# Double-buffering the three-way bf16 split of the Q/K projections by half-sequence, with one store semaphore per half

A Trainium2 kernel in raw Bass, reviewed for correctness before it was run.

## The reference

~~~python
import numpy as np
import jax
import jax.numpy as jnp
def _softmax(x, axis=-1):
    return jax.nn.softmax(x, axis=axis)
def _gelu(x):
    return jax.nn.gelu(x, approximate=True)
def _silu(x):
    return jax.nn.silu(x)
def _sigmoid(x):
    return jax.nn.sigmoid(x)
def _layernorm(x, axis=-1, eps=1e-05):
    m = jnp.mean(x, axis=axis, keepdims=True)
    v = jnp.var(x, axis=axis, keepdims=True)
    return (x - m) / jnp.sqrt(v + eps)
def _scatter_add(tgt, idx, src, axis=0):
    return tgt.at[idx].add(src)
def _segment_sum(src, seg, n):
    return jax.ops.segment_sum(src, seg, n)
kernel_name = 'mk_macaron_d1_jaxref_r4_257eb4'
def setup_inputs(seed: int=0):
    np.random.seed(seed)
    _w = jnp.asarray
    def _L0_attn_setup():
        import jax, jax.numpy as jnp
        import numpy as np
        MASK_VAL = -1000000000.0
        D_MODEL = 256
        N_HEADS = 16
        key = jax.random.key(seed)
        ks = jax.random.split(key, 7)
        b, n, d = (2, 512, D_MODEL)
        def xavier(k, shape):
            fan_in, fan_out = (shape[1], shape[0])
            lim = float(np.sqrt(6.0 / (fan_in + fan_out)))
            return jax.random.uniform(k, shape, jnp.float32, -lim, lim)
        return {'x': jax.random.normal(ks[0], (b, n, d), jnp.float32), 'Wq': xavier(ks[1], (d, d)), 'bq': jnp.zeros((d,), jnp.float32), 'Wkv': xavier(ks[2], (2 * d, d)), 'bkv': jnp.zeros((2 * d,), jnp.float32), 'Wo': xavier(ks[3], (d, d)), 'bo': jnp.zeros((d,), jnp.float32)}
    _L0_attn_in = _L0_attn_setup()
    def _L0_ffn_setup():
        import jax, jax.numpy as jnp
        import numpy as np
        CAPACITY_FACTOR = 1.25
        key = jax.random.key(seed)
        ks = jax.random.split(key, 6)
        B, S, H, E = (4, 1024, 256, 8)
        scale = 1.0 / np.sqrt(H)
        return {'tokens': jax.random.normal(ks[0], (B, S, H), dtype=jnp.float32), 'gate_w': jax.random.normal(ks[1], (E, H), dtype=jnp.float32) * scale, 'w1': jax.random.normal(ks[2], (E, H, H), dtype=jnp.float32) * scale, 'b1': jax.random.normal(ks[3], (E, H), dtype=jnp.float32) * 0.01, 'w2': jax.random.normal(ks[4], (E, H, H), dtype=jnp.float32) * scale, 'b2': jax.random.normal(ks[5], (E, H), dtype=jnp.float32) * 0.01}
    _L0_ffn_in = _L0_ffn_setup()
    _d = {'L0_attn_x': _L0_attn_in['x'], 'L0_attn_Wq': _L0_attn_in['Wq'], 'L0_attn_bq': _L0_attn_in['bq'], 'L0_attn_Wkv': _L0_attn_in['Wkv'], 'L0_attn_bkv': _L0_attn_in['bkv'], 'L0_attn_Wo': _L0_attn_in['Wo'], 'L0_attn_bo': _L0_attn_in['bo'], 'L0_ffn_gate_w': _L0_ffn_in['gate_w'], 'L0_ffn_w1': _L0_ffn_in['w1'], 'L0_ffn_b1': _L0_ffn_in['b1'], 'L0_ffn_w2': _L0_ffn_in['w2'], 'L0_ffn_b2': _L0_ffn_in['b2']}
    _x0 = _d['L0_attn_x']
    _d['L0_attn_x'] = jax.random.normal(jax.random.fold_in(jax.random.key(seed), 1), (8, 1024, 256), dtype=_x0.dtype)
    del _x0
    return _d
def reference(L0_attn_x, L0_attn_Wq, L0_attn_bq, L0_attn_Wkv, L0_attn_bkv, L0_attn_Wo, L0_attn_bo, L0_ffn_gate_w, L0_ffn_w1, L0_ffn_b1, L0_ffn_w2, L0_ffn_b2):
    def _L0_attn_ref(x, Wq, bq, Wkv, bkv, Wo, bo):
        import jax, jax.numpy as jnp
        import numpy as np
        MASK_VAL = -1000000000.0
        D_MODEL = 256
        N_HEADS = 16
        b, n, d = x.shape
        h = N_HEADS
        hd = d // h
        scale = hd ** (-0.5)
        q = x @ Wq.T + bq
        kv = x @ Wkv.T + bkv
        k, v = jnp.split(kv, 2, axis=-1)
        def to_heads(t):
            return t.reshape(b, n, h, hd).transpose(0, 2, 1, 3)
        q, k, v = (to_heads(q), to_heads(k), to_heads(v))
        dots = jnp.einsum('bhid,bhjd->bhij', q * scale, k)
        causal = jnp.triu(jnp.ones((n, n), bool), k=1)
        dots = jnp.where(causal, MASK_VAL, dots)
        attn = jax.nn.softmax(dots, axis=-1)
        out = jnp.einsum('bhij,bhjd->bhid', attn, v)
        out = out.transpose(0, 2, 1, 3).reshape(b, n, d)
        return out @ Wo.T + bo
    def _L0_ffn_ref(tokens, gate_w, w1, b1, w2, b2):
        import jax, jax.numpy as jnp
        import numpy as np
        CAPACITY_FACTOR = 1.25
        B, S, H = tokens.shape
        E = gate_w.shape[0]
        N = B * S
        cap = int(CAPACITY_FACTOR * N / E)
        x = tokens.reshape(N, H)
        probs = jax.nn.softmax(x @ gate_w.T, axis=-1)
        top2_w, top2_idx = jax.lax.top_k(probs, 2)
        a_e = top2_idx.reshape(-1)
        a_w = top2_w.reshape(-1)
        tok_id = jnp.arange(2 * N) // 2
        counts = jnp.bincount(a_e, length=E)
        keep = counts <= cap
        valid = keep[a_e]
        onehot = jax.nn.one_hot(a_e, E, dtype=jnp.int32)
        pos = jnp.take_along_axis(jnp.cumsum(onehot, axis=0) - 1, a_e[:, None], axis=1)[:, 0]
        p = jnp.where(valid, jnp.minimum(pos, cap - 1), cap)
        x_a = x[tok_id]
        buf = jnp.zeros((E, cap + 1, H), dtype=x.dtype).at[a_e, p].set(x_a)
        h = jax.nn.silu(jnp.einsum('ech,efh->ecf', buf, w1) + b1[:, None, :])
        y = jnp.einsum('ecf,egf->ecg', h, w2) + b2[:, None, :]
        contrib = y[a_e, p] * (a_w * valid.astype(x.dtype))[:, None]
        out = contrib.reshape(N, 2, H).sum(axis=1)
        return out.reshape(B, S, H)
    x = L0_attn_x
    x = x + 0.5 * _L0_ffn_ref(_layernorm(x, axis=-1), L0_ffn_gate_w, L0_ffn_w1, L0_ffn_b1, L0_ffn_w2, L0_ffn_b2)
    x = x + _L0_attn_ref(_layernorm(x, axis=-1), L0_attn_Wq, L0_attn_bq, L0_attn_Wkv, L0_attn_bkv, L0_attn_Wo, L0_attn_bo)
    x = x + 0.5 * _L0_ffn_ref(_layernorm(x, axis=-1), L0_ffn_gate_w, L0_ffn_w1, L0_ffn_b1, L0_ffn_w2, L0_ffn_b2)
    return x
_drawn_inputs = setup_inputs
def setup_inputs(seed=0):
    import zlib
    import numpy as np
    out = dict(_drawn_inputs(seed))
    spreads = {'L0_attn_bq': (0.0, 0.8), 'L0_attn_bkv': (0.0, 0.1), 'L0_attn_bo': (0.0, 0.1)}
    factors = {}
    for name, (base, spread) in spreads.items():
        noise = np.random.default_rng([zlib.crc32(name.encode()), seed]).standard_normal(out[name].shape)
        drawn = base * np.exp(spread * noise) if base else spread * noise
        out[name] = jnp.asarray(drawn.astype(out[name].dtype))
    for name, factor in factors.items():
        out[name] = (out[name] * factor).astype(out[name].dtype)
    return out
~~~

## The kernel before

This version passed the check below.

Parts that the change does not touch are left out, as marked.

~~~python
import concourse.bass as bass
from concourse import mybir
from contextlib import ExitStack
FP32 = mybir.dt.float32
BF16 = mybir.dt.bfloat16
INT32 = mybir.dt.int32
ALU = mybir.AluOpType
ACT = mybir.ActivationFunctionType
AX = mybir.AxisListType
ADD_REDUCE = bass.bass_isa.ReduceOp.add
B, S, D = 8, 1024, 256
H, HD = 16, 16
HG, NG = 4, 4
P = 128
TB = S // P
NT = B * TB
DC = D // P
CW = 512
CT = CW // P
NCH = B * S // CW
E = 8
CAP = int(1.25 * B * S / E)
EPS = 1e-5
KROWS = 6 * HD
MROWS = 3
VW = HD + 1
BIG = 3.0e38
NU = 48
NGRP = NU // HG
Q_PARTS = (0, 1, 2, 0, 1, 0)
K_PARTS = (0, 0, 0, 1, 1, 2)
STACK_DMAS = 12
# ... lines 33 to 44 left out
MAX_UNITS = max_units()
def step_plan(hg, prev, nxt):
# ... lines 47 to 49 left out
    def norm_jobs(kind, c, g):
# ... lines 51 to 53 left out
        put(g + 1, 0, ("lnaggr", kind, c))
    def project(hq, g):
        for c in range(2):
            put(g + 2 * c, 2, ("use", "qk", hq, c))
# ... lines 58 to 112 left out
    for g in range(NGRP):
        for h in range(HG):
            plan.append(("st", g, h))
            for _ in range((2, 1)[h % 2] if maxima and g < 8 else 0):
                plan.append(("s", u))
                u += 1
# ... lines 119 to 127 left out
def prologue_plan():
    plan = []
    for c in range(2):
        plan += [(3, "lnstat", "x", c, t) for t in range(CT)] + [(3, "lnaggr", "x", c)]
        plan += [(3, "lnnorm", "x", c, t) for t in range(CT)]
        plan += [(3, "use", "xt", c, j) for j in range(2)]
    for hq in range(3):
        for c in range(2):
            plan += [(3, "use", "qk", hq, c), (3, "q2", hq, c), (3, "q3", hq, c)]
        if hq == 0:
            plan += [(3, "s", u) for u in range(NU)]
            plan += [(3, "mfin",), (3, "use", "mtr"), (3, "mdma",)]
# ... lines 140 to 162 left out
SECTIONS, COUNTS_AFTER = make_sections()
def walk(eng, handle):
    for plan, times, b0, start in SECTIONS:
# ... lines 166 to 176 left out
        if times == 1:
            events(b0)
        else:
            with eng.Fori(b0, b0 + times) as b:
                events(b)
def wait(eng, sem, value):
    if not isinstance(value, int) or value > 0:
        eng.wait_ge(sem, value)
def program(nc, x, wqk_t, wv_t, wo_t, bqk, bv, bo, gate_t, w1_t, b1, w2_t, b2, out):
    with ExitStack() as ctx:
        ctx.enter_context(nc.allow_non_contiguous_dma(reason="biases and gate columns"))
        def sb(name, shape, dt=FP32):
            return ctx.enter_context(nc.sbuf_tensor(name, shape, dt))
        def pb(name):
            return ctx.enter_context(nc.psum_tensor(name, [P, CW], FP32))
        def sem(name):
            return ctx.enter_context(nc.semaphore(name))
        x_all = sb("x_all", [P, NT, D])
        w_qk = sb("w_qk", [P, DC, NG, P])
        w_v = sb("w_v", [P, DC, D])
        w_o = sb("w_o", [P, DC, D])
        w_gate = sb("w_gate", [P, DC, 32])
        qk_bias = sb("qk_bias", [P, NG])
        qk_scale = sb("qk_scale", [P, 1])
        v_bias = sb("v_bias", [P, DC])
        bo_row = sb("bo_row", [P, 1, D])
        ident = sb("ident", [P, P])
        ident16 = sb("ident16", [P, P], BF16)
        causal = sb("causal", [P, CW], BF16)
        neg_half = sb("neg_half", [P, CT])
        stats = sb("stats", [P, CT, 6])
        mean_var = sb("mean_var", [P, CT, 2])
        rstd = sb("rstd", [P, CT])
        xn = sb("xn", [P, CT, D])
        x_t = sb("x_t", [P, DC, S])
        xg_t = sb("xg_t", [P, DC, CW])
        qk32 = sb("qk32", [P, CW])
        rest = sb("rest", [P, CW])
        parts = sb("parts", [P, 3, CW], BF16)
        q_stack = sb("q_stack", [P, NG, HG, S], BF16)
        k_stack = sb("k_stack", [P, NG, HG, S], BF16)
        v_aug = sb("v_aug", [P, TB, H, VW])
        probs = sb("probs", [P, 2, HG, CW])
        o_raw = sb("o_raw", [P, S])
        sum_inv = sb("sum_inv", [P, CT * HG, 1])
        o_tok = sb("o_tok", [P, TB, D])
        o_t = sb("o_t", [P, DC, 2 * P])
        max_diag = sb("max_diag", [P, HG, TB])
        max_full = sb("max_full", [P, HG, CT])
        max_rest = sb("max_rest", [P, HG, TB])
        max_parts = sb("max_parts", [P, HG, MROWS, TB], BF16)
        max_t = sb("max_t", [HG * MROWS * TB, P], BF16)
        lg_t = sb("lg_t", [P, P])
        logits = sb("logits", [P, NT, E])
        rank = sb("rank", [P, 1, E])
        top = sb("top", [P, NT, 1])
        best = sb("best", [P, NT, 1])
        counts = sb("counts", [P, E])
        total = sb("total", [P, E])
        kept = sb("kept", [P, 1, E])
        any_kept = sb("any_kept", [P, 1])
        flag = sb("flag", [P, 1], INT32)
        chosen, work, left = (probs[:, 0, i, :].rearrange("p (t e) -> p t e", e=E) for i in range(3))
        moe_space = q_stack[:, :, :, :].rearrange("p g h s -> p (g h s)").bitcast(FP32)
        w1_e = moe_space[:, 0:512].rearrange("p (c f) -> p c f", c=DC)
        w2_e = moe_space[:, 512:1024].rearrange("p (c f) -> p c f", c=DC)
        b2_e = moe_space[:, 1024:1280].rearrange("p (t f) -> p t f", t=1)
        b1_e = moe_space[:, 1280:1282]
        hidden = moe_space[:, 2048:3072].rearrange("p (c t) -> p c t", c=DC)
        hidden_e = moe_space[:, 3072:4096].rearrange("p (c t) -> p c t", c=DC)
        y_e = moe_space[:, 4096:5120].rearrange("p (t f) -> p t f", t=CT)
        st_bank = [pb(f"st{i}") for i in range(3)]
        s_bank = [pb(f"s{i}") for i in range(3)]
        o_bank = pb("o_bank")
        misc = pb("misc")
        misc16 = misc[:, :].bitcast(BF16)
        part_dram = nc.dram_tensor("part_dram", [NG, 3, P, S], BF16, kind="Internal").ap()
        weights_in = sem("weights_in")
        consts_ready = sem("consts_ready")
        consts_step = sem("consts_step")
        x_in = [sem(f"x_in{i}") for i in range(4)]
        misc_full = sem("misc_full")
        misc_free = sem("misc_free")
        stats_ready = sem("stats_ready")
        rstd_ready = sem("rstd_ready")
        xn_ready = sem("xn_ready")
        rest_ready = sem("rest_ready")
        part2_ready = sem("part2_ready")
        part3_ready = sem("part3_ready")
        parts_out = sem("parts_out")
        stack_in = [sem(f"stack_in{i}") for i in range(NG)]
        st_full = sem("st_full")
        exp_done = sem("exp_done")
        sel_done = sem("sel_done")
        pv_done = sem("pv_done")
        o_out = sem("o_out")
        s_full = sem("s_full")
        max_done = sem("max_done")
        mparts_ready = sem("mparts_ready")
        max_in = [sem(f"max_in{i}") for i in range(NG)]
        bo_added = sem("bo_added")
        out_written = sem("out_written")
        counted = sem("counted")
        totalled = sem("totalled")
        flag_ready = sem("flag_ready")
        baton = [sem(f"baton{i}") for i in range(2)]
        moe_weights_in = [sem(f"moe_weights_in{i}") for i in range(2)]
        wait_passed = {name: sem(f"wait_passed_{name}") for name in ("sync", "gpsimd", "vector")}
        WEIGHT_DMAS = 7
        CONSTS = 2
        MIDDLE = B - 2
        STACK_IN, MAX_IN = 16 * STACK_DMAS, 16 * HG
        GATE_TURNS, CHUNK_TURNS, EXPERT_TURNS = 3, 5, 5
        TURNS = CHUNK_TURNS + E * EXPERT_TURNS
        def lin(b, k, c):
            return b * k + c
        def passed(eng, name):
            eng.sem_inc(wait_passed[name], 1)
        def x_tiles(t0, n):
# ... lines 296 to 298 left out
        def vector_stats(t, tile):
            nc.vector.bn_stats(stats[:, t, :], x_tiles(tile, 1)[:, 0, :])
        def vector_aggregate(eng):
            eng.drain()
            for t in range(CT):
                last = nc.vector.bn_aggr(mean_var[:, t, :], stats[:, t, :])
            return last
        def vector_normalise(t, tile):
            return nc.vector.tensor_scalar(xn[:, t, :], x_tiles(tile, 1)[:, 0, :], mean_var[:, t, 0:1],
                                           rstd[:, t:t + 1], ALU.subtract, ALU.mult)
        def pool_rstd(eng, fenced, value):
            nc.gpsimd.tensor_scalar_add(rstd[:, :], mean_var[:, :, 1], EPS).then_inc(fenced, 1)
            eng.wait_ge(fenced, value)
            return nc.gpsimd.tensor_tensor(rstd[:, :], rstd[:, :], neg_half[:, :], ALU.pow)
        rstd_sum = sem("rstd_sum")
        moe_rstd_sum = [sem(f"moe_rstd_sum{i}") for i in range(2)]
        def tensor_gate_logits():
# ... lines 316 to 319 left out
            return last
        def tensor_transpose_tiles(dst, src, t0):
            for dc in range(DC):
                for t in range(2):
                    i = 2 * dc + t
                    last = nc.tensor.transpose(dst[:, i * P:(i + 1) * P],
                                               src[:, t0 + t, dc * P:(dc + 1) * P], ident[:, :])
            return last
# ... lines 328 to 349 left out
        block = ctx.enter_context(nc.Block())
        @block.sync
        def _(eng):
            for k in range(4):
                eng.dma_start(x_tiles(k * CT, CT), x[k * CT:(k + 1) * CT, :, :].rearrange("t p d -> p t d"))\
                   .then_inc(x_in[k], 16)
            with eng.Fori(1, NCH // 4) as i:
                for k in range(4):
                    eng.wait_ge(x_in[k], i * 16)
                    passed(eng, "sync")
                    eng.dma_start(x_tiles(i * (4 * CT) + k * CT, CT),
                                  x[bass.ds(i * (4 * CT) + k * CT, CT), :, :].rearrange("t p d -> p t d"))\
                       .then_inc(x_in[k], 16)
            def moe_sync(layer):
                def expert(c, e):
                    eng.wait_ge(baton[layer], moe_value(c, e, 0))
                    passed(eng, "sync")
                    for dst, src in ((w1_e, w1_t[bass.ds(e, 1), :, :].rearrange("e (c p) f -> p (e c) f", p=P)),
                                     (w2_e, w2_t[bass.ds(e, 1), :, :].rearrange("e (c p) f -> p (e c) f", p=P)),
                                     (b1_e, b1[bass.ds(e, 1), :].rearrange("e (c p) -> p (e c)", p=P)),
                                     (b2_e, b2[bass.ds(e, 1), :].partition_broadcast(P))):
                        eng.dma_start(dst, src).then_inc(moe_weights_in[layer], 16)
                moe_experts(eng, layer, None, None, expert)
            def handle(b, n, hg, kind, *a):
                if kind == "q3":
                    hq, c = a
                    m = (4, hq if hg == 0 else hq + NG)
                    eng.wait_ge(part3_ready, lin(b, 2 * m[0], 2 * m[1] + c + 1))
                    passed(eng, "sync")
                    if c == 0:
                        wait(eng, stack_in[hq], lin(b, STACK_IN, 0 if hg == 0 else STACK_IN))
                    eng.dma_start(part_dram[hq, :, :, c * CW:(c + 1) * CW].rearrange("k p c -> p k c"),
                                  parts[:, :, :]).then_inc(parts_out, 16)
                    if c == 1:
                        eng.wait_ge(parts_out, lin(b, 32 * m[0], 32 * m[1] + 32))
                        passed(eng, "sync")
                        wait(eng, pv_done, lin(b, NGRP * m[0], NGRP * (m[1] - 3)))
                        for r in range(6):
                            for stack, part, row in ((q_stack, Q_PARTS[r], 0), (k_stack, K_PARTS[r], HG * HD)):
                                src = part_dram[hq, part, row:row + HG * HD, :]
                                eng.dma_start(stack[r * HD:(r + 1) * HD, hq, :, :],
                                              src.rearrange("(h d) c -> d h c", h=HG)).then_inc(stack_in[hq], 16)
                elif kind == "mdma":
                    hm = (hg + 1) % NG
                    eng.wait_ge(misc_free, n("use", 1))
                    for h in range(HG):
                        eng.dma_start(
                            q_stack[KROWS:KROWS + MROWS, hm, h, :].rearrange("k (t c) -> k t c", c=P),
                            max_t[h * MROWS * TB:(h + 1) * MROWS * TB, :]).then_inc(max_in[hm], 16)
                elif kind == "out":
                    eng.wait_ge(misc_free, n("use", 1))
                    passed(eng, "sync")
                    eng.dma_start(out[bass.ds(b * TB - TB, TB), :, :].rearrange("t p d -> p t d"),
                                  x_tiles(b * TB - TB, TB)).then_inc(out_written, 16)
            moe_sync(0)
            walk(eng, handle)
            eng.wait_ge(out_written, 16 * B)
# ... lines 407 to 410 left out
            with eng.Else():
                eng.nop()
        @block.gpsimd
        def _(eng):
            nc.gpsimd.memset(ident[:, :], 0.0)
            nc.gpsimd.memset(causal[:, :], 0.0)
            nc.gpsimd.memset(w_gate[:, :, E:32], 0.0)
            nc.gpsimd.memset(neg_half[:, :], -0.5)
            nc.gpsimd.memset(qk_scale[:, :], 1.0).then_inc(consts_step, 1)
            eng.wait_ge(consts_step, 1)
            nc.gpsimd.affine_select(out=ident[:, :], in_=ident[:, :], compare_op=ALU.not_equal, fill=1.0,
                                    base=0, pattern=[[-1, P]], channel_multiplier=1)
            nc.gpsimd.affine_select(out=causal[:, CW - P:CW], in_=causal[:, CW - P:CW], compare_op=ALU.is_ge,
                                    fill=-BIG, base=0, pattern=[[-1, P]], channel_multiplier=1)
            nc.gpsimd.memset(qk_scale[0:HG * HD, :], HD ** -0.5)
            for e in range(E):
                nc.gpsimd.memset(rank[:, 0, e:e + 1], float(E - e))
            nc.gpsimd.memset(v_aug[:, :, :, HD:VW], 1.0).then_inc(consts_step, 1)
            eng.wait_ge(consts_step, 2)
            nc.gpsimd.tensor_copy(ident16[:, :], ident[:, :]).then_inc(consts_ready, 1)
            with eng.Fori(0, NCH) as c:
                eng.wait_ge(stats_ready, c + 1)
                passed(eng, "gpsimd")
                pool_rstd(eng, rstd_sum, c + 1).then_inc(rstd_ready, 1)
            def moe_pool(layer):
                eng.wait_ge(counted, layer + 1)
                nc.gpsimd.partition_all_reduce(total[:, :], counts[:, :], P, ADD_REDUCE).then_inc(totalled, 1)
                def chunk(c):
                    eng.wait_ge(baton[layer], moe_value(c, None, 1))
                    passed(eng, "gpsimd")
                    pool_rstd(eng, moe_rstd_sum[layer], c + 1).then_inc(baton[layer], 1)
                moe_experts(eng, layer, None, chunk, lambda c, e: eng.nop())
            def handle(b, n, hg, kind, *a):
                if kind == "st":
                    g, h = a
                    if h == HG - 1 and group_shape(g)[3]:
                        eng.wait_ge(exp_done, lin(b, NU * NG, NU * hg + HG * g + HG))
                        passed(eng, "gpsimd")
                        now = probs[:, g % 2, :, 0:P]
                        nc.gpsimd.affine_select(out=now, in_=now, compare_op=ALU.is_ge, fill=0.0, base=0,
                                                pattern=[[0, HG], [1, P]], channel_multiplier=-1)\
                            .then_inc(sel_done, 1)
                elif kind == "lnaggr":
                    eng.wait_ge(stats_ready, n("lnaggr", 1))
                    passed(eng, "gpsimd")
                    pool_rstd(eng, rstd_sum, n("lnaggr", 1)).then_inc(rstd_ready, 1)
                elif kind == "use" and a[0] == "qk":
                    eng.wait_ge(misc_free, n("use", 2))
                    nc.gpsimd.tensor_tensor(rest[:, :], qk32[:, :], parts[:, 0, :], ALU.subtract)\
                        .then_inc(rest_ready, 1)
                elif kind == "q3":
                    hq, c = a
                    m = hq if hg == 0 else hq + NG
                    eng.wait_ge(part2_ready, lin(b, 2 * NG, 2 * m + c + 1))
                    nc.gpsimd.tensor_tensor(parts[:, 2, :], rest[:, :], parts[:, 1, :], ALU.subtract)\
                        .then_inc(part3_ready, 1)
                elif kind == "bo":
                    eng.wait_ge(xn_ready, n("lnnorm"))
                    now = x_tiles(b * TB + 2 * a[0], 2)
                    nc.gpsimd.tensor_tensor(now, now, bo_row[:, :, :].to_broadcast([P, 2, D]), ALU.add)\
                        .then_inc(bo_added, 1)
            eng.wait_ge(weights_in, 16 * WEIGHT_DMAS)
            moe_pool(0)
            walk(eng, handle)
            moe_pool(1)
        @block.scalar
        def _(eng):
            for dst, src in ((w_gate[:, :, 0:E], gate_t.rearrange("(c p) e -> p c e", p=P)),
                             (w_qk[:, :, :, :], wqk_t.rearrange("(c p) g f -> p c g f", p=P)),
                             (w_v[:, :, :], wv_t.rearrange("(c p) f -> p c f", p=P)),
                             (w_o[:, :, :], wo_t.rearrange("(c p) f -> p c f", p=P)),
                             (qk_bias[:, :], bqk.rearrange("g p -> p g")),
                             (v_bias[:, :], bv.rearrange("(c p) -> p c", p=P)),
                             (bo_row[:, :, :], bo.rearrange("(t d) -> t d", t=1).partition_broadcast(P))):
                eng.dma_start(dst, src).then_inc(weights_in, 16)
            eng.wait_ge(consts_ready, CONSTS)
            def gate_evictions(first, tile):
# ... lines 488 to 498 left out
            def moe_scalar(layer):
                def gate():
                    eng.wait_ge(baton[layer], 1)
                    nc.scalar.activation(work, left, ACT.Exp).then_inc(baton[layer], 1)
                def chunk(c):
                    eng.wait_ge(baton[layer], moe_value(c, None, 4))
                    for dc in range(DC):
                        last = nc.scalar.activation(xg_t[:, dc, :], st_bank[dc][:, :], ACT.Copy)
                    last.then_inc(baton[layer], 1)
                def expert(c, e):
                    eng.wait_ge(baton[layer], moe_value(c, e, 1))
                    for fc in range(DC):
                        nc.scalar.activation(hidden[:, fc, :], st_bank[fc][:, :], ACT.Identity,
                                             bias=b1_e[:, fc:fc + 1])
                    eng.drain()
                    nc.scalar.activation(hidden_e, hidden, ACT.Exp, scale=-1.0).then_inc(baton[layer], 1)
                moe_experts(eng, layer, gate, chunk, expert)
            def evict(b, n, hg, what, *a):
                if what in ("otr", "wo"):
                    return
                eng.wait_ge(misc_full, n("use", 1))
                if what == "v":
                    j = a[0]
                    nc.scalar.activation(v_aug[:, 2 * j:2 * j + 2, :, 0:HD],
                                         misc[:, :].rearrange("p (t h d) -> p t h d", t=2, d=HD), ACT.Copy)\
                        .then_inc(misc_free, 1)
                elif what == "qk":
                    hq, c = a
                    m = hq if hg == 0 else hq + NG
                    wait(eng, parts_out, lin(b, 32 * NG, 32 * m + 16 * c))
                    for dst in (qk32[:, :], parts[:, 0, :]):
                        last = nc.scalar.activation(dst, misc[:, :], ACT.Identity, bias=qk_bias[:, hq:hq + 1],
                                                    scale=qk_scale[:, :])
                    last.then_inc(misc_free, 1)
                elif what == "xt":
                    c, j = a
                    t0 = c * CW + 2 * j * P
                    nc.scalar.activation(x_t[:, :, t0:t0 + 2 * P], pair_view(), ACT.Copy).then_inc(misc_free, 1)
                elif what == "xg":
                    j = a[1]
                    nc.scalar.activation(xg_t[:, :, 2 * j * P:2 * (j + 1) * P], pair_view(), ACT.Copy)\
                        .then_inc(misc_free, 1)
                elif what == "lg":
                    nc.scalar.activation(lg_t[:, :], misc[:, 0:P], ACT.Copy).then_inc(misc_free, 1)
                elif what == "lt":
                    nc.scalar.activation(logits[:, bass.ds(b * TB + (a[0] * CT - TB), CT), :], logits_view(),
                                         ACT.Copy).then_inc(misc_free, 1)
                elif what == "ont":
                    for dc in range(DC):
                        last = nc.scalar.activation(o_t[:, dc, :], misc[:, dc * 2 * P:(dc + 1) * 2 * P],
                                                    ACT.Identity, bias=v_bias[:, dc:dc + 1])
                    last.then_inc(misc_free, 1)
                elif what == "mtr":
                    wait(eng, max_in[hg], lin(b, MAX_IN, MAX_IN))
                    nc.scalar.activation(max_t[:, :], misc16[0:HG * MROWS * TB, 0:P], ACT.Copy)\
                        .then_inc(misc_free, 1)
            def handle(b, n, hg, kind, *a):
                if kind == "st":
# ... lines 557 to 559 left out
                    if h == 0:
                        wait(eng, pv_done, lin(b, NGRP * NG, NGRP * hg + g - 1))
                    eng.wait_ge(st_full, lin(b, NU * NG, NU * hg + u + 1))
                    nc.scalar.activation(probs[:, g % 2, h, 0:CW - off], st_bank[u % 3][:, 0:CW - off], ACT.Exp)\
                        .then_inc(exp_done, 1)
                elif kind == "oev":
                    c = a[0]
                    eng.wait_ge(pv_done, lin(b, NGRP * NG, NGRP * hg + (CT, NGRP)[c]))
                    nc.scalar.activation(o_raw[:, c * CW:(c + 1) * CW], o_bank[:, :], ACT.Copy).then_inc(o_out, 1)
                elif kind == "use":
                    evict(b, n, hg, *a)
            moe_scalar(0)
            walk(eng, handle)
            moe_scalar(1)
        @block.vector
        def _(eng):
            for bank in st_bank + s_bank + [o_bank, misc]:
                nc.vector.memset(bank[:, :], 0.0)
            nc.vector.memset(k_stack[KROWS:P, :, :, :], 1.0).then_inc(misc_free, 1)
            eng.wait_ge(weights_in, 16 * WEIGHT_DMAS)
            nc.vector.tensor_scalar(qk_bias[0:HG * HD, :], qk_bias[0:HG * HD, :], HD ** -0.5, None, ALU.mult)\
                .then_inc(consts_ready, 1)
            eng.wait_ge(consts_ready, CONSTS)
# ... lines 583 to 594 left out
            def top2_and_counts(layer, uses):
                eng.wait_ge(misc_free, uses + 1)
                vec = nc.vector
                wide = lambda ap: ap.to_broadcast([P, NT, E])
                eng.drain()
                vec.tensor_copy(left, logits[:, :, :])
                for choice in range(2):
                    eng.drain()
                    vec.tensor_reduce(top[:, :, 0], left, AX.X, ALU.max)
                    eng.drain()
                    vec.tensor_tensor(work, left, wide(top[:, :, :]), ALU.is_equal)
                    eng.drain()
                    vec.tensor_tensor(work, work, wide(rank[:, :, :]), ALU.mult)
# ... lines 608 to 612 left out
                    if choice == 0:
                        vec.tensor_copy(chosen, work)
                        vec.scalar_tensor_tensor(out=left, in0=work, scalar=-BIG, in1=left, op0=ALU.mult,
                                                 op1=ALU.add)
                    else:
                        vec.tensor_tensor(chosen, chosen, work, ALU.add)
                eng.drain()
# ... lines 620 to 627 left out
            def moe_vector(layer):
                vec = nc.vector
                wide = lambda ap: ap.to_broadcast([P, NT, E])
                def gate():
                    vec.tensor_reduce(top[:, :, 0], logits[:, :, :], AX.X, ALU.max)
                    eng.drain()
                    vec.tensor_tensor(left, logits[:, :, :], wide(top[:, :, :]), ALU.subtract)\
                        .then_inc(baton[layer], 1)
                    eng.wait_ge(baton[layer], 2)
# ... lines 637 to 677 left out
            def handle(b, n, hg, kind, *a):
                if kind == "s":
                    u = a[0]
                    ib, h, j0, width, diag = MAX_UNITS[u]
                    eng.wait_ge(s_full, lin(b, NU * NG, NU * (hg + 1) + u + 1))
                    if diag:
                        passed(eng, "vector")
                    bank = s_bank[u % 3][:, 0:width]
                    if diag:
                        nc.vector.tensor_tensor_reduce(out=bank, in0=bank, in1=causal[:, CW - width:CW],
                                                       scale=1.0, scalar=-BIG, op0=ALU.add, op1=ALU.max,
                                                       accum_out=max_diag[:, h, ib:ib + 1]).then_inc(max_done, 1)
                    else:
                        nc.vector.tensor_reduce(max_full[:, h, ib - CT:ib - CT + 1], bank, AX.X, ALU.max)\
                            .then_inc(max_done, 1)
                elif kind == "mfin":
                    eng.drain()
                    late = max_diag[:, :, CT:TB]
                    nc.vector.tensor_tensor(late, late, max_full[:, :, :], ALU.max)
                    eng.drain()
                    nc.vector.tensor_scalar(max_parts[:, :, 0, :], max_diag[:, :, :], -1.0, None, ALU.mult)
                    eng.drain()
                    nc.vector.scalar_tensor_tensor(out=max_rest[:, :, :], in0=max_diag[:, :, :], scalar=-1.0,
                                                   in1=max_parts[:, :, 0, :], op0=ALU.mult, op1=ALU.subtract)
                    eng.drain()
                    nc.vector.tensor_copy(max_parts[:, :, 1, :], max_rest[:, :, :])
                    eng.drain()
                    nc.vector.tensor_tensor(max_parts[:, :, 2, :], max_rest[:, :, :], max_parts[:, :, 1, :],
                                            ALU.subtract).then_inc(mparts_ready, 1)
                elif kind in ("lnstat", "lnnorm"):
                    what, c, t = a
                    tile = lin(b, TB, (TB if what == "x" else -TB) + c * CT + t)
                    if kind == "lnstat":
                        if t == 0:
                            eng.drain()
                        vector_stats(t, tile)
                    else:
                        if t == 0:
                            eng.wait_ge(rstd_ready, n("lnaggr"))
                            eng.wait_ge(misc_full, n("use"))
                        vector_normalise(t, tile).then_inc(xn_ready, 1)
                elif kind == "lnaggr":
                    vector_aggregate(eng).then_inc(stats_ready, 1)
                elif kind == "q2":
                    hq, c = a
                    m = hq if hg == 0 else hq + NG
                    eng.wait_ge(rest_ready, lin(b, 2 * NG, 2 * m + c + 1))
                    nc.vector.tensor_copy(parts[:, 1, :], rest[:, :]).then_inc(part2_ready, 1)
                elif kind == "use" and a[0] == "otr":
                    hq, c = a[1:]
                    eng.wait_ge(misc_full, n("use", 1))
                    heads = misc[:, :].rearrange("p (q w) -> p q w", w=32)
                    nc.vector.reciprocal(sum_inv[:, :, :], heads[:, :, HD:VW])
                    eng.drain()
                    nc.vector.tensor_tensor(
                        o_tok[:, c * CT:(c + 1) * CT, hq * HG * HD:(hq + 1) * HG * HD]
                        .rearrange("p t (h d) -> p t h d", h=HG),
                        heads[:, :, 0:HD].rearrange("p (t h) d -> p t h d", t=CT),
                        sum_inv[:, :, :].to_broadcast([P, CT * HG, HD])
                        .rearrange("p (t h) d -> p t h d", t=CT), ALU.mult).then_inc(misc_free, 1)
                elif kind == "use" and a[0] == "wo":
                    j = a[1]
                    eng.wait_ge(misc_full, n("use", 1))
                    eng.wait_ge(bo_added, lin(b, 4, j + 1 - 4))
                    now = x_tiles(b * TB + (2 * j - TB), 2)
                    nc.vector.tensor_tensor(now, misc[:, :].rearrange("p (t d) -> p t d", t=2), now, ALU.add)\
                        .then_inc(misc_free, 1)
            top2_and_counts(0, 4 * NCH)
            moe_vector(0)
# ... lines 747 to 750 left out
        def _(eng):
# ... lines 752 to 786 left out
            def fill(b, n, hg, what, *a):
                wait(eng, misc_free, n("use", 1))
                if what == "v":
                    for t in range(2):
# ... lines 791 to 794 left out
                elif what == "qk":
                    hq, c = a
                    for dc in range(DC):
                        last = nc.tensor.matmul(misc[:, :], w_qk[:, dc, hq, :], x_t[:, dc, c * CW:(c + 1) * CW],
                                                start=dc == 0, stop=dc == DC - 1)
                elif what in ("xt", "xg"):
# ... lines 801 to 806 left out
                elif what == "otr":
                    c = a[1]
                    eng.wait_ge(o_out, lin(b, 2 * NG, 2 * hg + c - 1))
                    for t in range(CT):
                        t0 = c * CW + t * P
                        last = nc.tensor.transpose(misc[:, t * P:(t + 1) * P], o_raw[:, t0:t0 + P], ident[:, :])
                elif what == "ont":
# ... lines 814 to 819 left out
                elif what == "mtr":
                    eng.wait_ge(mparts_ready, lin(b, NG, hg + 2))
                    last = nc.tensor.transpose(misc16[0:HG * MROWS * TB, 0:P],
                                               max_parts[:, :, :, :].rearrange("p h k t -> p (h k t)"),
                                               ident16[:, :])
                last.then_inc(misc_full, 1)
            def handle(b, n, hg, kind, *a):
                if kind == "st":
# ... lines 828 to 830 left out
                    if u == 0:
                        eng.wait_ge(stack_in[hg], lin(b, STACK_IN, STACK_IN))
                        eng.wait_ge(max_in[hg], lin(b, MAX_IN, MAX_IN))
                    wait(eng, exp_done, lin(b, NU * NG, NU * hg + u - 2))
                    nc.tensor.matmul(st_bank[u % 3][:, 0:CW - off],
                                     k_stack[0:KROWS + MROWS, hg, h, jb * P:(jb + 1) * P],
                                     q_stack[0:KROWS + MROWS, hg, h, qc * CW + off:(qc + 1) * CW],
                                     start=True, stop=True).then_inc(st_full, 1)
                elif kind == "s":
# ... lines 840 to 842 left out
                    if u == 0:
                        eng.wait_ge(stack_in[hm], lin(b, STACK_IN, STACK_IN * (2 if hm == 0 else 1)))
                    wait(eng, max_done, lin(b, NU * NG, NU * (hg + 1) + u - 2))
                    nc.tensor.matmul(s_bank[u % 3][:, 0:width], q_stack[0:KROWS, hm, h, ib * P:(ib + 1) * P],
                                     k_stack[0:KROWS, hm, h, j0:j0 + width], start=True, stop=True)\
                        .then_inc(s_full, 1)
                elif kind == "pv":
                    g = a[0]
                    _, jb, off, diag = group_shape(g)
                    if g == 0:
                        wait(eng, o_out, lin(b, 2 * NG, 2 * hg))
                        if hg == 0:
                            eng.wait_ge(misc_free, n("use", 1))
                    if g == CT:
                        eng.wait_ge(o_out, lin(b, 2 * NG, 2 * hg + 1))
                    if diag:
                        eng.wait_ge(sel_done, lin(b, 8 * NG, 8 * hg + (g if g < CT else g - CT) + 1))
                    else:
                        eng.wait_ge(exp_done, lin(b, NU * NG, NU * hg + HG * g + HG))
                    for h in range(HG):
                        last = nc.tensor.matmul(o_bank[32 * h:32 * h + VW, off:CW], v_aug[:, jb, hg * HG + h, :],
# ... lines 864 to 871 left out
_OUT_SHAPE = (NT, P, D)
def kernel(L0_attn_x, L0_attn_Wq, L0_attn_bq, L0_attn_Wkv, L0_attn_bkv, L0_attn_Wo, L0_attn_bo,
# ... lines 874 to 899 left out
    args = [nc.dram_tensor(n, v.shape, mybir.dt.from_np(v.dtype), kind="ExternalInput").ap()
            for n, v in arrays.items()]
    out = nc.dram_tensor("out", _OUT_SHAPE, FP32, kind="ExternalOutput").ap()
# ... lines 903 to 906 left out
~~~

## The change

The Q/K projection is split into three bf16 parts on ScalarE, GpSimd and VectorE, then stored to a DRAM scratch and reloaded into the stacks. With one `parts` buffer, each eviction had to wait for the previous store. The change gives each half-sequence `c` its own `parts` slot and its own `parts_out` semaphore, so the store of one half overlaps the computation of the other. Explicit waits on `rest_ready` and `part3_ready` protect the still-single `qk32` and `rest`, and a print reports the SBUF that is left.

~~~diff
--- before.py
+++ after.py
@@ -211,9 +211,9 @@
         x_t = sb("x_t", [P, DC, S])
         xg_t = sb("xg_t", [P, DC, CW])
         qk32 = sb("qk32", [P, CW])
         rest = sb("rest", [P, CW])
-        parts = sb("parts", [P, 3, CW], BF16)
+        parts = sb("parts", [P, 2, 3, CW], BF16)
         q_stack = sb("q_stack", [P, NG, HG, S], BF16)
         k_stack = sb("k_stack", [P, NG, HG, S], BF16)
         v_aug = sb("v_aug", [P, TB, H, VW])
         probs = sb("probs", [P, 2, HG, CW])
@@ -244,8 +244,9 @@
         b1_e = moe_space[:, 1280:1282]
         hidden = moe_space[:, 2048:3072].rearrange("p (c t) -> p c t", c=DC)
         hidden_e = moe_space[:, 3072:4096].rearrange("p (c t) -> p c t", c=DC)
         y_e = moe_space[:, 4096:5120].rearrange("p (t f) -> p t f", t=CT)
+        print("SBUF left", nc.sbuf_bytes_remaining)
         st_bank = [pb(f"st{i}") for i in range(3)]
         s_bank = [pb(f"s{i}") for i in range(3)]
         o_bank = pb("o_bank")
         misc = pb("misc")
@@ -262,9 +263,9 @@
         xn_ready = sem("xn_ready")
         rest_ready = sem("rest_ready")
         part2_ready = sem("part2_ready")
         part3_ready = sem("part3_ready")
-        parts_out = sem("parts_out")
+        parts_out = [sem(f"parts_out{i}") for i in range(2)]
         stack_in = [sem(f"stack_in{i}") for i in range(NG)]
         st_full = sem("st_full")
         exp_done = sem("exp_done")
         sel_done = sem("sel_done")
@@ -378,12 +379,13 @@
                     passed(eng, "sync")
                     if c == 0:
                         wait(eng, stack_in[hq], lin(b, STACK_IN, 0 if hg == 0 else STACK_IN))
                     eng.dma_start(part_dram[hq, :, :, c * CW:(c + 1) * CW].rearrange("k p c -> p k c"),
-                                  parts[:, :, :]).then_inc(parts_out, 16)
+                                  parts[:, c, :, :]).then_inc(parts_out[c], 16)
                     if c == 1:
-                        eng.wait_ge(parts_out, lin(b, 32 * m[0], 32 * m[1] + 32))
-                        passed(eng, "sync")
+                        for half in range(2):
+                            eng.wait_ge(parts_out[half], lin(b, 16 * m[0], 16 * m[1] + 16))
+                            passed(eng, "sync")
                         wait(eng, pv_done, lin(b, NGRP * m[0], NGRP * (m[1] - 3)))
                         for r in range(6):
                             for stack, part, row in ((q_stack, Q_PARTS[r], 0), (k_stack, K_PARTS[r], HG * HD)):
                                 src = part_dram[hq, part, row:row + HG * HD, :]
@@ -454,16 +456,19 @@
                     eng.wait_ge(stats_ready, n("lnaggr", 1))
                     passed(eng, "gpsimd")
                     pool_rstd(eng, rstd_sum, n("lnaggr", 1)).then_inc(rstd_ready, 1)
                 elif kind == "use" and a[0] == "qk":
+                    hq, c = a[1:]
+                    m = hq if hg == 0 else hq + NG
+                    wait(eng, part3_ready, lin(b, 2 * NG, 2 * m + c))
                     eng.wait_ge(misc_free, n("use", 2))
-                    nc.gpsimd.tensor_tensor(rest[:, :], qk32[:, :], parts[:, 0, :], ALU.subtract)\
+                    nc.gpsimd.tensor_tensor(rest[:, :], qk32[:, :], parts[:, c, 0, :], ALU.subtract)\
                         .then_inc(rest_ready, 1)
                 elif kind == "q3":
                     hq, c = a
                     m = hq if hg == 0 else hq + NG
                     eng.wait_ge(part2_ready, lin(b, 2 * NG, 2 * m + c + 1))
-                    nc.gpsimd.tensor_tensor(parts[:, 2, :], rest[:, :], parts[:, 1, :], ALU.subtract)\
+                    nc.gpsimd.tensor_tensor(parts[:, c, 2, :], rest[:, :], parts[:, c, 1, :], ALU.subtract)\
                         .then_inc(part3_ready, 1)
                 elif kind == "bo":
                     eng.wait_ge(xn_ready, n("lnnorm"))
                     now = x_tiles(b * TB + 2 * a[0], 2)
@@ -524,10 +529,11 @@
                         .then_inc(misc_free, 1)
                 elif what == "qk":
                     hq, c = a
                     m = hq if hg == 0 else hq + NG
-                    wait(eng, parts_out, lin(b, 32 * NG, 32 * m + 16 * c))
-                    for dst in (qk32[:, :], parts[:, 0, :]):
+                    wait(eng, parts_out[c], lin(b, 16 * NG, 16 * m))
+                    wait(eng, rest_ready, lin(b, 2 * NG, 2 * m + c))
+                    for dst in (qk32[:, :], parts[:, c, 0, :]):
                         last = nc.scalar.activation(dst, misc[:, :], ACT.Identity, bias=qk_bias[:, hq:hq + 1],
                                                     scale=qk_scale[:, :])
                     last.then_inc(misc_free, 1)
                 elif what == "xt":
@@ -721,9 +727,9 @@
                 elif kind == "q2":
                     hq, c = a
                     m = hq if hg == 0 else hq + NG
                     eng.wait_ge(rest_ready, lin(b, 2 * NG, 2 * m + c + 1))
-                    nc.vector.tensor_copy(parts[:, 1, :], rest[:, :]).then_inc(part2_ready, 1)
+                    nc.vector.tensor_copy(parts[:, c, 1, :], rest[:, :]).then_inc(part2_ready, 1)
                 elif kind == "use" and a[0] == "otr":
                     hq, c = a[1:]
                     eng.wait_ge(misc_full, n("use", 1))
                     heads = misc[:, :].rearrange("p (q w) -> p q w", w=32)
~~~

## The check

The check is the build for the chip, then a run in the instruction-level simulator with its race detector on. The run must end, and the outputs must be finite and agree with the reference within bounds. The ways it can end:

A. it passes
B. a data race: two accesses to the same memory (SBUF, PSUM or DRAM) that nothing orders, a PSUM bank conflict among them
C. a semaphore race: a wait that different increments can meet, or an increment or clear that is not ordered with a wait and can change what the wait sees
D. deadlock or hang: instructions wait on each other for ever, whether the build finds the cycle, the simulator stops, or the run times out
E. NaN or inf turns up in an output or on the way
F. wrong values: finite, but they differ from the reference by more than the check allows
G. a read of memory that was never written or still holds another tile's data, or an access out of bounds
H. the build refuses the kernel: no space, an operand or instruction that the hardware rules do not allow, or a check of the builder such as low-precision accumulation
I. the chip stops the program with an error

## The review, before the run

Let M = 4·batch + hq count projections. The handler's `m` gives 4b + m = M, with b = -1 in the prologue. The items run in the order (M,0), (M,1), (M+1,0) and so on.

**SBUF space.** This place deserves the least trust. `parts` grows from 3072 to 6144 bytes per partition. The largest entries are:
- `x_all` 65536
- the two stacks 2 × 32768
- `probs` 16384
- `v_aug` 8704
- `x_t` and `o_tok` 8192 each

All listed tensors sum to about 212612 bytes. Padding the small ones to 32 bytes gives about 212768. The Trainium skill's SBUF page puts usable space at about 208 KiB, which is 212992. That fits with little to spare, and a few hidden constants still fit. Coarser padding, such as 64 bytes, would not fit. The new `print("SBUF left", nc.sbuf_bytes_remaining)` also needs that attribute to exist.

**`parts_out[c]` counts.** Each M adds 16 per half.
- ScalarE waits for `16 * NG * b + 16 * m` = 16M, meaning the store of (M-1, c) has landed.
- Sync waits for 16(M+1) on both halves before the stack loads read `part_dram`.
- In the prologue the values are 16·hq and 16·hq + 16, and zero is skipped by `wait`.
- Store (M, c) depends on the eviction that waited for store (M-1, c), so each semaphore has only one DMA in flight. One shared semaphore would have been ambiguous here; two are not.

**`parts[:, c, 0]`.** ScalarE rewrites it after the store of (M-1, c). That store followed `part3_ready`, so GpSimd's read also came earlier. Safe.

**`parts[:, c, 1]` and `parts[:, c, 2]`.** VectorE waits for `rest_ready` 2M+c+1. That increment follows `misc_free`, which follows the ScalarE eviction that waited on `parts_out[c]`. GpSimd's q3 follows through `part2_ready`. Safe.

**`qk32`, still single.** The new wait on `rest_ready` ≥ 2M+c covers every earlier subtraction that read it. Safe.

**`rest`, still single.** Its readers are VectorE's q2 and GpSimd's q3. q3 waits for q2 through `part2_ready`, and the new wait on `part3_ready` ≥ 2M+c covers q3. This wait is on GpSimd's own semaphore, which is right because consecutive Pool instructions are not a barrier. Safe.

**`part_dram`.** The two halves now store concurrently, to disjoint columns `c * CW:(c + 1) * CW`. The runs interleave in DRAM, so only a detector that compares bounding ranges would object. Reuse of the hq region is still held by the `stack_in[hq]` wait at c == 0, and c == 1 follows on the same issuing engine.

**Overshoot.** `part3_ready` can now reach the second half's count before sync has passed its wait for the first. GpSimd is its only incrementer, in order, so the meaning of each count stays unique. `exp_done` already runs ahead of GpSimd's waits in the same way.

**Deadlock.** The plan is unchanged. Every new wait was already implied by the old `parts_out` wait, since the previous store needed the previous q3. The wait graph is therefore weaker than one that completed.

**Lost implied order.** The old ScalarE wait also tied ScalarE to sync's progress. `max_t` has its own `max_in` wait, the stacks have `pv_done` and `stack_in`, and `out` has sync's `out_written` wait before `moe_sync(1)`. Nothing else visible relied on it.

**Shapes and code.** `parts[:, c, :, :]` is [P, 3, CW], matching the rearranged DRAM slice. `hq, c = a[1:]` matches `("qk", hq, c)`. Every visible use of `parts` and `parts_out` was converted. The semaphore count is under 60.

**Numerics and uninitialised reads.** The arithmetic is the same. All three planes of a slot are written before its store, and both halves land before the stack loads.

Chances: A 81%, B 4%, C 3%, D 2%, E 0.5%, F 1%, G 1%, H 7%, I 0.5%.

Forecast: A

## The result

The version passed the check.

## Which parts matter

Each of these was run through the same check:

- the change without its part at lines 266 to 385 (from `parts_out = sem("parts_out")`) of the kernel before: was refused by the build ("AssertionError: in_.size() = 393216, out.size() = 196608 in_.shape = (128, 2, 3, 512), out.shape = (128, 3, 512) /   line 406, in _: walk(eng, handle) /   line 178, in walk: events(b0)")
- the change without its part at lines 458 to 459 (from `eng.wait_ge(misc_free, n("use", 2))`) of the kernel before: was refused by the build ("AssertionError: tensor_tensor free size mismatch: AP[0] has 512 elements per partition, AP[2] has 1536 elements per partition /   line 476, in _: walk(eng, handle) /   line 178, in walk: events(b0)")
- the change without its part at lines 528 to 725 (from `wait(eng, parts_out, lin(b, 32 * NG, 32 * m + 16 * c))`) of the kernel before: was refused by the build ("AssertionError: activation free size mismatch: AP[0] has 1536 elements per partition, AP[1] has 512 elements per partition /   line 178, in walk: events(b0) /   line 174, in events: handle(b, n, hg, kind, *a)")

## Why

The change lets the second half of a projection begin while the first half's store is still in flight. For each buffer that the old ScalarE wait on one `parts_out` had guarded, the protection therefore had to be replaced or found in another wait. Count projections as M, with halves c = 0 and 1. The prologue numbers below take b = -1, which makes the printed formulas start at zero; the lines that set it are left out.

**The store slots.** ScalarE rewrites `parts[:, c, 0, :]` after `wait(eng, parts_out[c], lin(b, 16 * NG, 16 * m))`. That value is 16M, so the store of (M-1, c) has landed. Store (M, c) needs `part3_ready`, which comes after that eviction, so each semaphore has at most one DMA in flight. Had both halves stayed on one semaphore, a partial count could have mixed increments from two stores. The Trainium skill's DMA page describes that ambiguity and advises one semaphore per in-flight slot.

**The scratch reload.** Before the stack loads, sync waits for both halves at `16 * m[1] + 16`. Issue order on one queue does not by itself order completion. Reuse of the scratch region is still held by the `stack_in[hq]` wait at c == 0, and half 1 is issued later by the same engine.

**`qk32`, still single.** The new `wait(eng, rest_ready, lin(b, 2 * NG, 2 * m + c))` holds it. For the first projection's second half the value is -8 + 9 = 1, so GpSimd has finished the first subtraction. At that item the `parts_out[1]` wait has value zero and is skipped. Without the `rest_ready` wait, no printed line would keep ScalarE from overwriting `qk32` while GpSimd reads it. That version was not run.

**`rest`, still single.** GpSimd's q3 waits for `part2_ready`, so VectorE's read is finished before GpSimd reaches the next subtraction. The new `part3_ready` wait also covers GpSimd's own q3 read. Whether the check would object without that second wait was not run.

**Counts and cycles.** `part3_ready` may now be one item ahead of sync's wait. It goes no further, because the eviction of (M+1, c) needs the store of (M, c). GpSimd alone increments it, in order. Each new wait asks for something the old store chain already required, so no wait cycle was added.

**Space.** The listed tensors come to 212612 bytes per partition after the change, against about 212992 usable. The build accepted this and also the attribute `nc.sbuf_bytes_remaining`. The printed figure is not shown.

**What the runs settle.** The full version passed, which covers build, races, termination and values together. All three runs with a part left out were refused for mismatched sizes, for example "in_.shape = (128, 2, 3, 512), out.shape = (128, 3, 512)". They show that the shape edits belong together. They do not show that any one wait is needed, because none of those versions reached the simulator.

## On a chip

The simulator pass does not show whether the overlapped stores save time on trn2; no timing is shown. Both stores use the same 16 DMA engines, as the Trainium skill's DMA page states, so the gain would have to come from hiding store latency, and that is unmeasured.

## The review in hindsight

The forecast was right. The deciding steps were the count showing one DMA in flight per `parts_out[c]`, and the check that `qk32` and `rest`, which were not doubled, each got a wait of their own. The SBUF sum was also worth doing, since it left very little.

One argument was weak. The review called the `part3_ready` wait "right because consecutive Pool instructions are not a barrier". The Trainium skill's GPSIMD page states that hazard for partitions written by a different core. Here q3 and the next subtraction are elementwise on the same partitions, and VectorE's read is already closed by q3's `part2_ready` wait. The wait is harmless, but that reason does not show it to be necessary.

## What to carry to other kernels

When one buffer of a chain is doubled and its wait relaxed, list every other buffer that the old wait protected. For each one that stays single, name the wait that still protects it, as q3's `part2_ready` wait does here for VectorE's read of `rest`, or add one, as `rest_ready` does for `qk32`. Give each DMA slot that can be in flight its own semaphore, and have a consumer of both slots wait for both. When space is nearly full, add up the bytes before doubling anything.
